# A change to a kernel

A Trainium2 kernel in raw Bass. Each change is traced through the code before it is run; then its result is given, and at the end why.

## The inputs

The reference program's inputs, by name, type and shape:

~~~text
L0_attn_hidden_states: float32 [4, 512, 512]
L0_attn_w_q_down: float32 [512, 192]
L0_attn_w_q_up_nope: float32 [192, 4096]
L0_attn_w_q_up_rope: float32 [192, 2048]
L0_attn_w_kv_down: float32 [512, 64]
L0_attn_w_k_rope: float32 [512, 64]
L0_attn_w_uk: float32 [4096, 64]
L0_attn_w_uv: float32 [4096, 64]
L0_attn_w_out: float32 [4096, 512]
L0_ffn_W_base: float32 [512, 512]
L0_ffn_b_base: float32 [512]
L0_ffn_lora_A: float32 [16, 8, 512]
L0_ffn_lora_B: float32 [16, 512, 8]
L0_ffn_router_W: float32 [16, 512]
L0_ffn_router_b: float32 [16]
L0_ffn_domain_prior: float32 [16]
L0_ffn_active: int32 [4]
~~~

## The kernel

This version passes the check below. Parts that the changes do not touch are left out, as marked.

~~~python
from contextlib import ExitStack
import numpy as np
import concourse.bass as bass
from concourse import mybir
F32 = mybir.dt.float32
F32R = mybir.dt.float32r
BF16 = mybir.dt.bfloat16
I32 = mybir.dt.int32
ALU = mybir.AluOpType
ACT = mybir.ActivationFunctionType
AX = mybir.AxisListType.X
P = 128
NB, S, D = 4, 512, 512
ST = S // P
KC = D // P
H = 32
QL, KVL, DN, DR, DV = 192, 64, 128, 64, 128
HD = KVL + DR
# ... lines 19 to 27 left out
PAIRS = H // 2
STEPS = 3 * ST
FIRST, DOWN = ST, 2 * ST
# ... lines 31 to 34 left out
UNITS = 5
BODY_PAIRS = 4
# ... lines 37 to 48 left out
HEAD_BLOCKS = 11
PT_BLOCKS = 2 * HEAD_BLOCKS
OUT_SLOT = {1: 0, 4: 1}
# ... lines 52 to 57 stand in the diff
        "L0_attn_w_kv_down", "L0_attn_w_k_rope", "L0_attn_w_uk", "L0_attn_w_uv", "L0_attn_w_out",
        "L0_ffn_W_base", "L0_ffn_b_base", "L0_ffn_lora_A", "L0_ffn_lora_B", "L0_ffn_router_W",
# ... lines 60 to 70 left out
def build(nc, hidden, w_q_down, w_q_up_nope, w_q_up_rope, w_kv_down, w_k_rope, w_uk, w_uv, w_out,
          W_base, b_base, lora_A, lora_B, router_W, router_b, domain_prior, active,
          rope_cos, rope_sin, out):
    with ExitStack() as ctx:
        def sem(name):
            return ctx.enter_context(nc.semaphore(name))
# ... lines 77 to 79 left out
        def place(name, shape, dt, at=None):
            size = int(np.prod(shape[1:])) * mybir.dt.size(dt)
            size = (size + 31) // 32 * 32
            where = cursor if at is None else at
            t = nc.alloc_sbuf_tensor_at(name, list(shape), dt, offset=where[0])
            where[0] += size
            assert where[0] <= sbuf_end, (name, where[0] - sbuf_end)
            return t
# ... lines 88 to 92 left out
        wq1_hi = place("wq1_hi", [P, H, HD], F32R)
        wq1_lo = place("wq1_lo", [P, H, HD], F32R)
        wq2 = place("wq2", [P, H, HD], F32R)
        x_sb = place("x_sb", [P, ST, D], F32)
# ... lines 97 to 116 left out
        region_a = [cursor[0]]
        wo_hi = place("wo_hi", [P, PAIRS, D], F32R)
        wo_lo = place("wo_lo", [P, PAIRS, D], F32R)
# ... lines 120 to 130 stand in the diff
        base_staging = [rb[0]]
        xT_hi = [place(f"xT_hi{i}", [P, KC, P], F32R, rb) for i in range(2)]
# ... lines 133 to 153 left out
        after_outputs = [rb[0]]
# ... lines 155 to 159 left out
        qT_lo = [place(f"qT_lo{i}", [P, 2, S], F32R, rb) for i in range(2)]
        stats = place("stats", [P, ST, 6], F32, after_outputs)
# ... lines 162 to 171 stand in the diff
        X, Z = [xz[:, 0, :] for xz in XZ], [xz[:, 1, :] for xz in XZ]
        score_ps, probT_ps = X, Z
# ... lines 174 to 180 stand in the diff
        active_in, x_in = sem("active_in"), [sem(f"x_in{t}") for t in range(ST)]
# ... lines 182 to 188 stand in the diff
        loraT_ps, lora_hi_set, lora_lo_set = sem("loraT_ps"), sem("lora_hi_set"), sem("lora_lo_set")
        upT_ps, up_hi, up_lo = sem("upT_ps"), sem("up_hi"), sem("up_lo")
        prior_eps, prior_ln, prior_set = sem("prior_eps"), sem("prior_ln"), sem("prior_set")
        down_hi_set, rope_hi_set = sem("down_hi_set"), sem("rope_hi_set")
        down_lo_set, rope_lo_set = sem("down_lo_set"), sem("rope_lo_set")
        nopeT_ps, nopeTa_set, nopeTb_set = sem("nopeT_ps"), sem("nopeTa_set"), sem("nopeTb_set")
        fold_ps, fold_hi, fold_lo = sem("fold_ps"), sem("fold_hi"), sem("fold_lo")
# ... lines 196 to 217 stand in the diff
        var_set, eps_added, rough_set = sem("var_set"), sem("eps_added"), sem("rough_set")
        newton_set, rstd_set = sem("newton_set"), sem("rstd_set")
        down_newton_set, down_rstd_set = sem("down_newton_set"), sem("down_rstd_set")
        xT_ps, xT_hi_set, xT_lo_set = sem("xT_ps"), sem("xT_hi_set"), sem("xT_lo_set")
        z_ps, logit_set, max_set, logit_exp_set = sem("z_ps"), sem("logit_set"), sem("max_set"), sem("logit_exp_set")
        sum_inv_set, alpha_set, za_set = sem("sum_inv_set"), sem("alpha_set"), sem("za_set")
        zT_ps, zT_hi_set, zT_lo_set = sem("zT_ps"), sem("zT_hi_set"), sem("zT_lo_set")
        y_done, x_updated, z_static = sem("y_done"), sem("x_updated"), sem("z_static")
        x_out = [sem(f"x_out{t}") for t in range(ST)]
        down_ps, down_set, k_cos_set, k_rot_set = sem("down_ps"), sem("down_set"), sem("k_cos_set"), sem("k_rot_set")
        ckT_ps, ckT_hi, ckT_lo = sem("ckT_ps"), sem("ckT_hi"), sem("ckT_lo")
        scores_ps, neg_max_set, prob_set = sem("scores_ps"), sem("neg_max_set"), sem("prob_set")
        inv_sum_set, prob_scaled, probT_done = sem("inv_sum_set"), sem("prob_scaled"), sem("probT_done")
        probT_by_act, probT_by_dve = sem("probT_by_act"), sem("probT_by_dve")
        pv_done = sem("pv_done")
        oT_hi_set, oT_lo_set = sem("oT_hi_set"), sem("oT_lo_set")
# ... lines 234 to 240 stand in the diff
            if s >= DOWN:
                return (Y[0], XZ[1])[s % 2]
            return (XZ[1], Y[1], Y[0])[s % 3]
# ... lines 244 to 251 left out
        def known(g, u, least):
            return not isinstance(g, int) or BODY * g + u >= least
# ... lines 254 to 257 left out
        def output_rows(u):
            p, k = u // UNITS, u % UNITS
            slots = OUT_SLOT if u < BODY else OUT_SLOT_TAIL
            return 2 * ((p + 1) % 2) + slots[k] if k in slots else None
        def oT_buffer(q):
            return 2 if q % 2 else (q // 2) % 2
        def probT_unit(v):
# ... lines 265 to 267 left out
            at = HEAD_BLOCKS * (k % 2) + k // 2
# ... lines 269 to 283 left out
        LAST_PAIR = PAIRS - 1
        with nc.Block() as block:
            @block.sync
            def _(sp):
                def sequence(b, last):
                    if not last:
                        sp.wait_ge(scores_ps, SLOTS * (b + 1))
                        for t in range(ST):
                            sp.dma_start(x_next[:, t, :], hidden[bass.ds(b + 1, 1), t * P:(t + 1) * P, :]
                                         .rearrange("a p d -> (a p) d")).then_inc(x_in[t], 16)
                    for t in range(ST):
# ... lines 295 to 306 stand in the diff
                                     .rearrange("(h d) o -> d h o", d=DV)).then_inc(out_in[j], 16)
                def load_rope():
                    sp.dma_start(rope_a[:], w_q_up_rope[0:P, :].rearrange("q (h d) -> q h d", d=DR)).then_inc(rope_in, 16)
                    for j in range(2):
                        sp.dma_start(rope_bb[64 * j:64 * j + 64, :, :],
                                     w_q_up_rope[P:QL, :].rearrange("q (h d) -> q h d", d=DR)).then_inc(rope_in, 16)
                def opening():
                    sp.dma_start(active_sb[:], active.unsqueeze(0)).then_inc(active_in, 16)
                    sp.dma_start(bias_nat[:], b_base.rearrange("(c p) -> p c", p=P),
                                 allow_slow_non_contiguous=True).then_inc(lora_in, 16)
                    sp.wait_ge(active_in, 16)
                    chosen = []
                    for e in range(NE):
                        a = sp.value_load(active_sb[0:1, e:e + 1], min_val=0, max_val=lora_A.shape[0] - 1)
                        chosen.append(a)
                        sp.dma_start(lora_nat[e * R:(e + 1) * R, :],
                                     lora_A[bass.ds(a, 1), :, :].rearrange("e r h -> (e r) h")).then_inc(lora_in, 16)
                        sp.dma_start(lora_nat[NZ + e:NZ + e + 1, :], router_W[bass.ds(a, 1), :]).then_inc(lora_in, 16)
                        sp.dma_start(up_b[:, :, e, :],
                                     lora_B[bass.ds(a, 1), :, :].rearrange("e (c p) r -> p (e c) r", p=P)
                                     ).then_inc(lora_in, 16)
                    for e, a in enumerate(chosen):
                        sp.dma_start(router_row[:, e:e + 1],
# ... lines 330 to 335 stand in the diff
                    sp.dma_start(down_nat[:, :, QL + KVL:DC],
                                 w_k_rope.rearrange("(c p) n -> p c n", p=P)).then_inc(down_in, 16)
                    sp.dma_start(nope_a[:, 16:32, :], w_q_up_nope[0:P, 16 * DN:32 * DN]
# ... lines 339 to 348 stand in the diff
                sequence(NB - 1, True)
                for t in range(ST):
                    sp.wait_ge(x_out[t], 16 * NB)
            @block.gpsimd
            def _(pool):
# ... lines 354 to 360 left out
                def rough_deviations(group, s, n):
                    pool.wait_ge(var_set, group + 1)
                    nc.gpsimd.tensor_tensor(var_eps[:, s:s + n], moments[:, s:s + n, 1],
                                            eps.broadcast_to([P, n]), ALU.add).then_inc(eps_added, 1)
                    pool.wait_ge(eps_added, group + 1)
                    nc.gpsimd.tensor_tensor(rough[:, s:s + n], var_eps[:, s:s + n],
                                            minus_half.broadcast_to([P, n]), ALU.pow).then_inc(rough_set, 1)
                def down_deviations(b, s):
                    d, at = 4 * b + s - DOWN, slice(s, s + 1)
                    group = GROUPS_0 + GROUPS * (b + 1) - ST + s - DOWN
# ... lines 371 to 386 left out
                def opening():
# ... lines 388 to 397 left out
                    pool.affine_select(out=mask[:, S - P:S], in_=mask[:, S - P:S], compare_op=ALU.is_ge, fill=MASKED,
                                       base=0, pattern=[[-1, P]], channel_multiplier=1).then_inc(mask_set, 1)
# ... lines 400 to 412 stand in the diff
                    group = GROUPS_0 + GROUPS * b
                    if end > FIRST:
                        rough_deviations(group, FIRST, ST)
                    rough_deviations(group + (1 if end > FIRST else 0), 0, 2)
# ... lines 417 to 445 left out
            def _(pe):
# ... lines 447 to 521 left out
                def transpose_nope(g, j):
                    for h in range(4):
                        nc.tensor.transpose(nopeTa_ps[j][:, h * P:(h + 1) * P],
                                            nope_a[:, 4 * g + h, :], ident[:])
                    for h in range(4):
                        last = nc.tensor.transpose(nopeTb_ps[j][:, h * 64:(h + 1) * 64],
# ... lines 528 to 565 stand in the diff
                    q_products(b + 1, 0, 0, True)
                    transpose_down(b, STEPS - 1)
# ... lines 568 to 572 left out
                def opening():
# ... lines 574 to 592 left out
                    pe.wait_ge(nope_in[0], 32)
# ... lines 594 to 596 left out
                    pe.wait_ge(uk_in, 16)
# ... lines 598 to 605 stand in the diff
                    pe.wait_ge(down_hi_set, 1)
                    pe.wait_ge(down_lo_set, 1)
                    pe.wait_ge(fold_hi, G4)
# ... lines 609 to 615 stand in the diff
                        pe.wait_ge(xT_lo_set, s - FIRST + 1)
# ... lines 617 to 619 left out
                        if s + 1 < STEPS:
                            transpose_x(-1, s + 1)
                        for i in FOLDS[s][0]:
                            fold_output(i)
# ... lines 624 to 630 stand in the diff
                    pe.wait_ge(outw_hi, PAIRS)
                    pe.wait_ge(outw_lo, PAIRS)
# ... lines 633 to 650 left out
                def q_products(b, n, half, opening):
# ... lines 652 to 656 left out
                    for tt in range(2):
                        rows = slice((2 * half + tt) * P, (2 * half + tt + 1) * P)
                        parts = ((cq_hi[:, 0, rows], cols[0]), (cq_hi[:, 0, rows], cols[1]), (cq_lo[:, 0, rows], cols[0]),
# ... lines 660 to 725 left out
                def output(b, g, p, t):
                    two = output_group(g, p)
                    first_pair = 2 * output_group(0, p)
                    n = 32 * b + 4 * two + t
                    if t == 0:
                        pe.wait_ge(oT_hi_set, 16 * b + 2 * two + 2)
                        pe.wait_ge(oT_lo_set, 16 * b + 2 * two + 2)
                    if not (isinstance(two, int) and two == 0 and t == 0):
                        pe.wait_ge(y_added, n)
                    for k in range(2):
                        last = output_products(two, oT_buffer(first_pair + k), t, k, out_ps)
                    last.then_inc(y_ps, 1)
                def output_products(two, buffer, t, k, bank):
                    rows = slice((ST - 1 - t) * P, (ST - t) * P)
# ... lines 740 to 744 left out
                def last_outputs(b):
# ... lines 746 to 753 left out
                    for t in range(ST):
                        if t == ST - 1:
                            output_products(two, oT_buffer(PAIRS - 2), t, 0, last_out_ps[t])
                        output_products(two, oT_buffer(PAIRS - 1), t, 1, last_out_ps[t]).then_inc(y_ps, 1)
                def attend(b):
                    def work(g, u):
# ... lines 760 to 762 left out
                        queries = within(g, u, UNITS * LAST_PAIR - 1)
                        n = BODY_PAIRS * g + p + 1
                        if k in (0, 2) and queries:
                            q_products(b, n, k // 2, False)
                        if k == PV_SLOT and known(g, u, UNITS):
# ... lines 768 to 777 stand in the diff
                with loop(pe, 0, NB - 1) as b:
                    attend(b)
                    steps(b, STEPS)
# ... lines 781 to 783 left out
            def _(act):
                def xT_high(b, s):
                    act.wait_ge(xT_ps, 12 * b + 8 + s + 1)
                    nc.scalar.activation(xT_hi[s % 2][:].rearrange("p c q -> p (c q)"), X[0],
                                         ACT.Copy).then_inc(xT_hi_set, 1)
# ... lines 789 to 795 left out
                def down_copies(b, s):
                    t, d = s - DOWN, 4 * (b + 1) + s - DOWN
                    act.wait_ge(k_cos_set, d + 1)
                    flat, bank = down[s % 2][:].rearrange("p a r -> p (a r)"), banks_of(s, first(b + 1))[:, 0, :]
                    nc.scalar.activation(flat[:, 0:QL], bank[:, 0:QL], ACT.Copy)
                    nc.scalar.activation(flat[:, QL:2 * P + KVL], bank[:, P:QL + KVL], ACT.Copy)
                    nc.scalar.activation(ckv[:, t, :], bank[:, QL:QL + KVL], ACT.Copy).then_inc(down_set, 1)
                def ckT_high(b, s):
                    bank = banks_of(s, first(b + 1))[:, 1, :]
                    rows = slice((s - DOWN) * P, (s - DOWN + 1) * P)
                    act.wait_ge(ckT_ps, 4 * (b + 1) + s - DOWN + 1)
                    nc.scalar.activation(cq_hi[:, :, rows], bank[:, 0:2 * P].rearrange("p (a q) -> p a q", a=2), ACT.Copy)
                    nc.scalar.activation(kT_hi[:, rows], bank[:, 2 * P:3 * P], ACT.Copy,
                                         scale=SCORE_SCALE).then_inc(ckT_hi, 1)
                def base_high(c):
# ... lines 811 to 838 stand in the diff
                    qT_high(b + 1, 0, 0, 0)
                    q_latent(b + 1, 0, 1)
                    qT_high(b + 1, 0, 1, 0)
                def opening():
                    act.dma_start(wbase_nat[:], W_base.rearrange("(c p) h -> p c h", p=P)).then_inc(ffn_in, 16)
                    for t in range(ST):
                        act.dma_start(x_sb[:, t, :], hidden[0, t * P:(t + 1) * P, :]).then_inc(x_in[t], 16)
                    act.dma_start(uk_sb[:], w_uk.rearrange("(h d) r -> d h r", d=DN)).then_inc(uk_in, 16)
# ... lines 847 to 854 left out
                    nc.scalar.activation(wb_hi[:, :, OH:W0], weights_ps[1][:, 0:KC * (NZ + NE)]
                                         .rearrange("p (c n) -> p c n", c=KC), ACT.Copy).then_inc(lora_hi_set, 1)
                    act.wait_ge(upT_ps, 1)
                    nc.scalar.activation(lora_up[:], weights_ps[0], ACT.Copy).then_inc(up_hi, 1)
                    act.wait_ge(prior_eps, 1)
                    nc.scalar.activation(prior_row, prior_raw[:], ACT.Ln).then_inc(prior_ln, 1)
                    for s in range(FIRST, DOWN):
                        if s > FIRST:
                            z_high(-1, s - 1)
# ... lines 864 to 874 stand in the diff
                    for s in range(DOWN, STEPS):
                        if s > DOWN:
                            ckT_high(-1, s - 1)
                        if s + 1 < STEPS:
# ... lines 879 to 953 left out
            def _(dve):
                def source(b, s):
                    return x_next if FIRST <= s < DOWN and not first(b + 1) else x_sb
                def row_stats(b, s, before=None):
                    if before is not None:
                        dve.wait_ge(stats_set, before)
                    if FIRST <= s < DOWN:
                        dve.wait_ge(x_in[s - FIRST], 16 * (b + 2))
                    nc.vector.bn_stats(stats[:, s % ST, :], source(b, s)[:, s % ST, :]).then_inc(stats_set, 1)
                def row_moments(s):
                    return nc.vector.bn_aggr(moments[:, s, :], stats[:, s % ST, :])
                def deviations(group, s, n, roughs):
                    at = slice(s, s + n)
                    dve.wait_ge(rough_set, roughs)
                    nc.vector.tensor_tensor(newton[:, at], rough[:, at], rough[:, at], ALU.mult).then_inc(newton_set, 1)
                    dve.wait_ge(newton_set, 3 * group + 1)
                    nc.vector.tensor_tensor(newton[:, at], newton[:, at], var_eps[:, at], ALU.mult).then_inc(newton_set, 1)
                    dve.wait_ge(newton_set, 3 * group + 2)
                    nc.vector.tensor_scalar(newton[:, at], newton[:, at], -0.5, 1.5, ALU.mult, ALU.add).then_inc(newton_set, 1)
                    dve.wait_ge(newton_set, 3 * group + 3)
                    nc.vector.tensor_tensor(rstd[:, at], newton[:, at], rough[:, at], ALU.mult).then_inc(rstd_set, 1)
                    dve.wait_ge(rstd_set, group + 1)
                def norm(b, s, start=0):
                    if s >= start + 2:
                        dve.wait_ge(xT_ps, 12 * b + 8 + s - 1)
                    nc.vector.tensor_scalar(xn[s % 2][:], source(b, s)[:, s % ST, :], moments[:, s, 0:1],
                                            rstd[:, s:s + 1], ALU.subtract, ALU.mult).then_inc(xn_set, 1)
# ... lines 981 to 1033 left out
                def ckT_low(b, s):
                    bank = banks_of(s, first(b + 1))[:, 1, :]
                    rows = slice((s - DOWN) * P, (s - DOWN + 1) * P)
# ... lines 1037 to 1043 left out
                def base_low(c):
                    dve.wait_ge(base_hi, c + 1)
                    nc.vector.tensor_tensor(wb_lo[:, c, 0:OH], weights_ps[c % 2][:, 0:OH], f32(wb_hi[:, c, 0:OH]),
                                            ALU.subtract)
                    nc.vector.tensor_tensor(wb_lo[:, c, W0:WB], weights_ps[c % 2][:, OH:D], f32(wb_hi[:, c, W0:WB]),
                                            ALU.subtract).then_inc(base_lo, 1)
                def fill_up():
                    dve.wait_ge(lora_in, 16 * (3 * NE + 1))
                    dve.wait_ge(up_zeroed, 1)
                    for j in range(2):
# ... lines 1054 to 1084 stand in the diff
                    ckT_low(b, STEPS - 1)
                    qT_low(b + 1, 0, 0, 0)
                    q_rotary(b + 1, 0, 1)
                    qT_low(b + 1, 0, 1, 0)
                def opening():
# ... lines 1090 to 1113 stand in the diff
                    dve.wait_ge(gate_in, 16 * 2 * NE)
                    nc.vector.tensor_scalar(prior_raw[:], prior_raw[:], EPS_PRIOR, None, ALU.add).then_inc(prior_eps, 1)
# ... lines 1116 to 1128 left out
                            xT_low(-1, s + 1)
                    update_rows(-1, DOWN - 2)
# ... lines 1131 to 1147 stand in the diff
                        output_lo(i)
                    for s in range(DOWN, STEPS):
                        if DOWN < s < STEPS - 1:
                            norm(-1, s + 1, FIRST)
# ... lines 1152 to 1155 left out
                        for i in FOLDS[s][0]:
                            output_lo(i)
                        key_rotary(-1, s)
                        for i in FOLDS[s][1]:
# ... lines 1160 to 1166 stand in the diff
                    for t in (2, 3):
                        row_stats(b, t)
                    xT_low(b, 0, 12 * b + 8 + (2 * ST if end > FIRST else ST))
                    row_moments(2)
                    row_moments(3).then_inc(var_set, 1)
# ... lines 1172 to 1208 left out
                def q_rotary(b, n, half):
                    m = 32 * b + 2 * n + half
                    dve.wait_ge(q_done, m + 1)
                    if not (isinstance(n, int) and n == 0 and half == 0):
                        dve.wait_ge(qT_done, m)
                    for tt in range(2):
                        t = 2 * half + tt
                        q = q_ps[:, tt * 256:(tt + 1) * 256].rearrange("p (h r) -> p h r", h=2)[:, :, KVL:HD] \
                            .rearrange("p h (k f) -> p h k f", k=2)
                        nc.vector.tensor_tensor(q_tok[:, tt, :, KVL:HD].rearrange("p h (k f) -> p h k f", k=2), q,
                                                cos_sb[:, t, :].unsqueeze(1).unsqueeze(1).broadcast_to([P, 2, 2, HALF]),
                                                ALU.mult)
                        last = nc.vector.tensor_tensor(q_sin[:, 2 * tt:2 * tt + 2, :, :], q,
                                                       sin_sb[:, t, :, :].unsqueeze(1).broadcast_to([P, 2, 2, HALF]),
                                                       ALU.mult)
                    last.then_inc(q_rot_set, 1)
                def qT_low(b, n, half, par):
                    dve.wait_ge(qT_hi_set, 32 * b + 2 * n + half + 1)
                    at = slice(half * 256, (half + 1) * 256)
# ... lines 1228 to 1237 left out
                def last_outputs(b, more):
                    count = 12 * b + 8 + (ST if more else 0)
                    for t in range(ST):
                        if t in (1, 2):
                            dve.wait_ge(stats_set, count + t)
                        add_output(b, PAIRS // 2 - 1, t, last_out_ps[t])
                        if t in (1, 2):
                            done = row_moments(t - 1)
                            if t == 2:
                                done.then_inc(var_set, 1)
# ... lines 1248 to 1254 stand in the diff
                        row_stats(b, s, count + s - FIRST if s > FIRST else None)
                        if s > FIRST:
                            row_moments(s - 1)
                    dve.wait_ge(stats_set, count + ST)
                def attend(b, more):
                    def work(g, u):
# ... lines 1261 to 1264 left out
                        n1 = BODY_PAIRS * g + p + 1
                        queries = within(g, u, UNITS * LAST_PAIR - 1)
                        if within(g, u, SLOTS - 1):
                            dve.wait_ge(scores_ps, 80 * b + BODY * g + u + 1)
                            nc.vector.memset(wait_slots[:, u % RING:u % RING + 1], 0.0)
                            for m, (_, i, c) in enumerate(MEMBERS[k]):
                                w = (i + 1) * P
                                bank = score_ps[u % 2][:, c:c + w]
                                last = nc.vector.tensor_tensor_reduce(bank, bank, mask[:, S - w:S], -1.0, HIGHEST,
                                                                      ALU.add, ALU.min, neg_max[:, u % RING, m:m + 1])
                            last.then_inc(neg_max_set, 1)
                        if known(g, u, 1) and within(g, u, SLOTS):
# ... lines 1277 to 1288 stand in the diff
                        if known(g, u, T_LAG) and within(g, u, SLOTS - 1 + T_LAG) and v % UNITS not in ACT_BANKS:
                            copy_probT(dve, nc.vector, b, g, v)
                        if output_rows(u) is not None and known(g, u, 3 * UNITS):
                            add_output(b, output_group(g, p), output_rows(u))
# ... lines 1293 to 1320 left out
~~~

## The check

Each version is built for the chip and then run in the instruction-level simulator with its race detector on. The run must end, and the outputs must be finite and agree with the reference within bounds. A version can fail by a data race, a semaphore race, a deadlock, NaN or inf, wrong values, a read of memory that it has not written, or a refusal by the build. The simulator fills memory that was never written with NaN and refuses most reads of bytes that still belong to an earlier tile. The race detector takes semaphore waits and drains, with what follows from them, as order. Queue order serves between TensorE's matmuls and transposes, except in the row-tile case below; on another engine it does not order a compute instruction's write after an earlier compute instruction's read, whatever the distance. It also counts as data races, when nothing orders them, two engines on one PSUM bank and 32-partition quadrant, reads included; two matmuls from different row tiles of one tiling mode into one bank and quadrant; and two Pool instructions in which different Q7 cores both read or both write the same 16 partitions, the cores being counted from each operand's start partition. A wait on an engine's compute instruction covers its earlier compute instructions. Most reads of SBUF or PSUM bytes last written under another tensor's name are refused, padding included.

## Change 1, to the kernel above

~~~diff
--- before.py
+++ after.py
@@ -52,6 +52,7 @@
 OUT_SLOT_TAIL = {1: 0, 2: 1}
 TAIL = UNITS + 1
 ACT_BANKS = (0, 2, 4)
+SLOTS_OUT = 4
 ACT_COPIES = (1, 1, 2, 2, 3)
 DVE_COPIES = (0, 1, 1, 2, 2)
 _INS = ["L0_attn_hidden_states", "L0_attn_w_q_down", "L0_attn_w_q_up_nope", "L0_attn_w_q_up_rope",
@@ -120,11 +121,11 @@
         region_b0 = cursor[0]
         nope_a = place("nope_a", [P, H, DN], F32, region_a)
         nope_b = place("nope_b", [64, H, DN], F32, region_a)
+        rope_a = place("rope_a", [P, H, DR], F32, region_a)
+        rope_bb = place("rope_bb", [P, H, DR], F32, region_a)
+        uk_sb = place("uk_sb", [P, H, KVL], F32, region_a)
         nopeT_a = [place(f"nopeT_a{i}", [P, 4, P], F32, region_a) for i in range(2)]
         nopeT_b = [place(f"nopeT_b{i}", [P, 4, 64], F32, region_a) for i in range(2)]
-        uk_sb = place("uk_sb", [P, H, KVL], F32, region_a)
-        rope_a = place("rope_a", [P, H, DR], F32, region_a)
-        rope_bb = place("rope_bb", [P, H, DR], F32, region_a)
         assert region_a[0] <= region_b0
         rb = [region_b0]
         xn = [place(f"xn{i}", [P, D], F32, rb) for i in range(2)]
@@ -162,10 +163,10 @@
         moments = place("moments", [P, STEPS, 2], F32, after_outputs)
         var_eps, rough, newton, rstd = (place(n, [P, STEPS], F32, after_outputs) for n in
                                         ("var_eps", "rough", "newton", "rstd"))
-        uv_nat = [place(f"uv_nat{i}", [P, 4, KVL], F32, after_outputs) for i in range(2)]
+        uv_nat = [place(f"uv_nat{i}", [P, 2, KVL], F32, after_outputs) for i in range(SLOTS_OUT)]
         assert after_outputs[0] <= after_scores[0]
         fold_staging = [after_scores[0]]
-        wout_nat = [place(f"wout_nat{i}", [P, 4, D], F32, fold_staging) for i in range(2)]
+        wout_nat = [place(f"wout_nat{i}", [P, 2, D], F32, fold_staging) for i in range(SLOTS_OUT)]
         x_next = place("x_next", [P, ST, D], F32, after_scores)
         Y = [ctx.enter_context(nc.psum_tensor(f"Y{i}", [P, 2, 512], F32)) for i in range(2)]
         XZ = [ctx.enter_context(nc.psum_tensor(f"XZ{i}", [P, 2, 512], F32)) for i in range(2)]
@@ -174,7 +175,8 @@
         o_ps, out_ps, q_ps, qT_ps = Y[0][:, 0, :], Y[0][:, 1, :], Y[1][:, 0, :], Y[1][:, 1, :]
         weights_ps = (Z[0], Y[1][:, 1, :])
         nopeTa_ps, nopeTb_ps, fold_banks = (Y[0][:, 0, :], X[0]), (Y[0][:, 1, :], Z[0]), (Y[1][:, 0, :], Y[1][:, 1, :])
-        outw_banks = (Y[0][:, 0, :], Y[0][:, 1, :], Z[0])
+        def outw_bank(i):
+            return (X[1], Z[1])[i % 2] if i < PAIRS // 2 else (Y[0][:, 0, :], Y[0][:, 1, :], Z[0])[(i - PAIRS // 2) % 3]
         last_out_ps = (Y[0][:, 1, :], Y[1][:, 0, :], Y[1][:, 1, :], Y[0][:, 0, :])
         def f32(t):
             return t.bitcast(F32)
@@ -182,7 +184,7 @@
         tables_in, ffn_in, lora_in, gate_in = sem("tables_in"), sem("ffn_in"), sem("lora_in"), sem("gate_in")
         down_in, rope_in, uk_in = sem("down_in"), sem("rope_in"), sem("uk_in")
         nope_in = [sem(f"nope_in{i}") for i in range(2)]
-        out_in = [sem(f"out_in{i}") for i in range(2)]
+        out_in = [sem(f"out_in{i}") for i in range(SLOTS_OUT)]
         ident_set, mask_set, up_zeroed, consts_set = sem("ident_set"), sem("mask_set"), sem("up_zeroed"), sem("consts_set")
         up_filled = sem("up_filled")
         baseT_ps, base_hi, base_lo = sem("baseT_ps"), sem("base_hi"), sem("base_lo")
@@ -196,22 +198,14 @@
         outw_ps, outw_hi, outw_lo = sem("outw_ps"), sem("outw_hi"), sem("outw_lo")
         stats_set = sem("stats_set")
         G4 = H // 4
-        FOLDS_FIRST = (0, 1)
-        FOLDS = {8: ((2,), (3, 4)), 9: ((5,), (6, 7)), 10: ((8,), (9, 10)), 11: ((11,), (12, 13, 14, 15))}
+        FOLDS_FIRST = (8,)
+        FOLDS = {8: ((9,), (10,)), 9: ((11,), (12,)), 10: ((13,), (14,)), 11: ((15,), ())}
         def loop(eng, start, end):
             return nc.Fori(start, end, engines=(eng.engine,), hint_back_edge=True)
         def rounds(eng, n, body):
             body(0)
             with loop(eng, 1, n) as i:
                 body(i)
-        def pipelined(eng, body, between):
-            body(0)
-            between()
-            with loop(eng, 1, G4 // 2 - 1) as i:
-                body(i)
-            body(G4 // 2 - 1)
-        def final(g):
-            return isinstance(g, int) and g == G4 - 1
         def first(i):
             return isinstance(i, int) and i == 0
         xn_set = sem("xn_set")
@@ -234,7 +228,7 @@
         q_done, q_lat_set, q_rot_set, q_tok_set = sem("q_done"), sem("q_lat_set"), sem("q_rot_set"), sem("q_tok_set")
         qT_done, qT_hi_set, qT_lo_set = sem("qT_done"), sem("qT_hi_set"), sem("qT_lo_set")
         y_ps, y_added = sem("y_ps"), sem("y_added")
-        GROUPS_0, GROUPS = 2, 3 + ST
+        GROUPS_0, GROUPS = 3, 3 + ST
         def banks_of(s, opening=False):
             if opening:
                 return (Y[1], XZ[1])[s % 2]
@@ -295,12 +289,12 @@
                         sp.wait_ge(x_updated, 8 * b + 4 + t + 1)
                         sp.dma_start(out[bass.ds(b, 1), t * P:(t + 1) * P, :].rearrange("a p d -> (a p) d"),
                                      x_sb[:, t, :]).then_inc(x_out[t], 16)
-                def load_out(i):
-                    for j in range(2):
-                        g = 2 * i + j
-                        if not first(i):
-                            sp.wait_ge(outw_ps, 2 * (g - 1))
-                        rows = bass.ds(g * (4 * DV), 4 * DV)
+                def load_out(r):
+                    for j in range(SLOTS_OUT):
+                        i = SLOTS_OUT * r + j
+                        if not first(r):
+                            sp.wait_ge(outw_ps, i - SLOTS_OUT + 1)
+                        rows = bass.ds(i * (2 * DV), 2 * DV)
                         sp.dma_start(uv_nat[j][:], w_uv[rows, :]
                                      .rearrange("(h d) r -> d h r", d=DV)).then_inc(out_in[j], 16)
                         sp.dma_start(wout_nat[j][:], w_out[rows, :]
@@ -330,6 +324,7 @@
                                      router_b[bass.ds(a, 1)].unsqueeze(0).broadcast_to([P, 1])).then_inc(gate_in, 16)
                         sp.dma_start(prior_raw[:, e:e + 1],
                                      domain_prior[bass.ds(a, 1)].unsqueeze(0).broadcast_to([P, 1])).then_inc(gate_in, 16)
+                    load_rope()
                     sp.dma_start(down_nat[:, :, 0:QL], w_q_down.rearrange("(c p) n -> p c n", p=P)).then_inc(down_in, 16)
                     sp.dma_start(down_nat[:, :, QL:QL + KVL],
                                  w_kv_down.rearrange("(c p) n -> p c n", p=P)).then_inc(down_in, 16)
@@ -339,10 +334,9 @@
                                  .rearrange("q (h d) -> q h d", d=DN)).then_inc(nope_in[1], 16)
                     sp.dma_start(nope_b[:, 16:32, :], w_q_up_nope[P:QL, 16 * DN:32 * DN]
                                  .rearrange("q (h d) -> q h d", d=DN)).then_inc(nope_in[1], 16)
-                    load_rope()
                     sp.dma_start(cos_sb[:], rope_cos).then_inc(tables_in, 16)
                     sp.dma_start(sin_sb[:], rope_sin).then_inc(tables_in, 16)
-                    rounds(sp, G4 // 2, load_out)
+                    rounds(sp, PAIRS // SLOTS_OUT, load_out)
                 opening()
                 with loop(sp, 0, NB - 1) as b:
                     sequence(b, False)
@@ -400,13 +394,18 @@
                     pool.wait_ge(consts_set, 1)
                     pool.wait_ge(ident_set, 3)
                     z_constants()
-                    rough_deviations(0, FIRST, ST)
+                    rough_deviations(0, FIRST, 1)
+                    rough_deviations(1, FIRST + 1, ST - 1)
+                    pool.wait_ge(rope_hi_set, 1)
+                    nc.gpsimd.tensor_tensor(wq2[64:P, :, KVL:HD], rope_bb[64:P, :, :], f32(wq2[64:P, :, KVL:HD]),
+                                            ALU.subtract).then_inc(rope_lo_set, 1)
+                    pool.wait_ge(rope_hi_set, 2)
+                    pool.wait_ge(rope_lo_set, 1)
+                    nc.gpsimd.tensor_tensor(wq1_lo[:, :, KVL:HD], rope_a[:], f32(wq1_hi[:, :, KVL:HD]),
+                                            ALU.subtract).then_inc(rope_lo_set, 1)
                     pool.wait_ge(down_hi_set, 1)
                     nc.gpsimd.tensor_tensor(wd_lo[:], down_nat[:], f32(wd_hi[:]), ALU.subtract).then_inc(down_lo_set, 1)
-                    rough_deviations(1, DOWN, ST)
-                    pool.wait_ge(rope_hi_set, 1)
-                    nc.gpsimd.tensor_tensor(wq1_lo[:, :, KVL:HD], rope_a[:], f32(wq1_hi[:, :, KVL:HD]),
-                                            ALU.subtract).then_inc(rope_lo_set, 1)
+                    rough_deviations(2, DOWN, ST)
                     for half in range(2):
                         halves(0, 0, half)
                 def steps(b, end):
@@ -528,38 +527,36 @@
                                                    nope_b[:, 4 * g + h, :],
                                                    ident[0:64, 0:64])
                     last.then_inc(nopeT_ps, 1)
-                def fold_query(i):
-                    for j in range(2):
-                        g = 2 * i + j
-                        if g + 1 == G4 // 2:
-                            pe.wait_ge(nope_in[1], 32)
-                        if not final(g):
-                            transpose_nope(g + 1, 1 - j)
-                        pe.wait_ge(nopeTa_set, g + 1)
-                        pe.wait_ge(nopeTb_set, g + 1)
-                        if not first(i):
-                            pe.wait_ge(fold_hi, g - 1)
-                            pe.wait_ge(fold_lo, g - 1)
-                        for h in range(4):
-                            uk = uk_sb[:, bass.ds(4 * g + h, 1), :].rearrange("p a r -> p (a r)")
-                            for c, parts in enumerate((nopeT_a[j][:, h, 0:64], nopeT_a[j][:, h, 64:P])):
-                                nc.tensor.matmul(fold_banks[j][64 * c:64 * c + 64, h * KVL:(h + 1) * KVL], parts, uk,
-                                                 start=True, stop=True, tile_position=(0, 64 * c))
-                            for c in range(2):
-                                last = nc.tensor.matmul(fold_banks[j][64 * c:64 * c + 64, 256 + h * KVL:256 + (h + 1) * KVL],
-                                                        nopeT_b[j][:, h, :], uk, start=True, stop=True,
-                                                        tile_position=(0, 64 * c))
-                        last.then_inc(fold_ps, 1)
+                def fold_query(g):
+                    j = g % 2
+                    pe.wait_ge(nopeTa_set, g + 1)
+                    pe.wait_ge(nopeTb_set, g + 1)
+                    if g >= 2:
+                        pe.wait_ge(fold_hi, g - 1)
+                        pe.wait_ge(fold_lo, g - 1)
+                    for h in range(4):
+                        uk = uk_sb[:, 4 * g + h, :]
+                        for c, parts in enumerate((nopeT_a[j][:, h, 0:64], nopeT_a[j][:, h, 64:P])):
+                            nc.tensor.matmul(fold_banks[j][64 * c:64 * c + 64, h * KVL:(h + 1) * KVL], parts, uk,
+                                             start=True, stop=True, tile_position=(0, 64 * c))
+                        for c in range(2):
+                            last = nc.tensor.matmul(fold_banks[j][64 * c:64 * c + 64, 256 + h * KVL:256 + (h + 1) * KVL],
+                                                    nopeT_b[j][:, h, :], uk, start=True, stop=True,
+                                                    tile_position=(0, 64 * c))
+                    last.then_inc(fold_ps, 1)
                 def fold_output(i):
-                    j, at = (i // 2) % 2, 2 * (i % 2)
-                    pe.wait_ge(out_in[j], 32 * (i // 4 + 1))
-                    if i >= 3:
-                        pe.wait_ge(outw_hi, i - 2)
+                    j = i % SLOTS_OUT
+                    pe.wait_ge(out_in[j], 32 * (i // SLOTS_OUT + 1))
+                    if i in (0, 1):
+                        pe.wait_ge(x_updated, ST)
+                    elif i < PAIRS // 2:
+                        pe.wait_ge(outw_lo, i - 1)
+                    elif i >= PAIRS // 2 + 3:
                         pe.wait_ge(outw_lo, i - 2)
-                    bank = outw_banks[i % 3]
+                    bank = outw_bank(i)
                     for h in range(2):
-                        last = nc.tensor.matmul(bank[64 * h:64 * h + 64, :], uv_nat[j][:, at + h, :],
-                                                wout_nat[j][:, at + h, :], start=True, stop=True, tile_position=(0, 64 * h))
+                        last = nc.tensor.matmul(bank[64 * h:64 * h + 64, :], uv_nat[j][:, h, :],
+                                                wout_nat[j][:, h, :], start=True, stop=True, tile_position=(0, 64 * h))
                     last.then_inc(outw_ps, 1)
                 def first_queries(b):
                     pe.wait_ge(x_updated, 8 * b + 4 + DOWN)
@@ -598,8 +595,15 @@
                     pe.wait_ge(zT_hi_set, ST)
                     pe.wait_ge(zT_lo_set, ST)
                     pe.wait_ge(x_updated, ST - 1)
-                    for i in range(G4 // 2):
-                        fold_query(i)
+                    for g in range(G4):
+                        if g + 1 == G4 // 2:
+                            pe.wait_ge(nope_in[1], 32)
+                        if g + 1 < G4:
+                            transpose_nope(g + 1, (g + 1) % 2)
+                        fold_query(g)
+                        if g:
+                            fold_output(g - 1)
+                    fold_output(G4 - 1)
                     transpose_x(-1, DOWN)
                     for i in FOLDS_FIRST:
                         fold_output(i)
@@ -609,7 +613,9 @@
                     pe.wait_ge(fold_lo, G4)
                     pe.wait_ge(x_updated, ST)
                     for s in range(DOWN, STEPS):
-                        if s >= DOWN + 2:
+                        if s == DOWN + 1:
+                            pe.wait_ge(outw_lo, PAIRS // 2)
+                        elif s >= DOWN + 2:
                             pe.wait_ge(ckT_hi, s - DOWN - 1)
                             pe.wait_ge(ckT_lo, s - DOWN - 1)
                         pe.wait_ge(xT_hi_set, s - FIRST + 1)
@@ -624,7 +630,7 @@
                         down_products(-1, s, 1)
                         for i in FOLDS[s][1]:
                             fold_output(i)
-                    pe.wait_ge(rope_lo_set, 1)
+                    pe.wait_ge(rope_lo_set, 2)
                     pe.wait_ge(ckT_hi, ST - 1)
                     pe.wait_ge(ckT_lo, ST - 1)
                     first_queries(-1)
@@ -768,10 +774,10 @@
                             pv(b, g, p - 1)
                         if known(g, u, T_LAG) and within(g, u, SLOTS - 1 + T_LAG):
                             transpose_probs(b, g, u - T_LAG)
+                        if output_rows(u) is not None and known(g, u, 3 * UNITS):
+                            output(b, g, p, output_rows(u))
                         if k in (1, 3) and queries:
                             q_transposes(b, n, k // 2, False)
-                        if output_rows(u) is not None and known(g, u, 3 * UNITS):
-                            output(b, g, p, output_rows(u))
                     attention((b, pe), work, TAIL)
                     last_outputs(b)
                 opening()
@@ -811,28 +817,24 @@
                     act.wait_ge(baseT_ps, c + 1)
                     nc.scalar.activation(wb_hi[:, c, 0:OH], weights_ps[c % 2][:, 0:OH], ACT.Copy)
                     nc.scalar.activation(wb_hi[:, c, W0:WB], weights_ps[c % 2][:, OH:D], ACT.Copy).then_inc(base_hi, 1)
-                def rotary_hi():
+                def rotary_hi(half):
                     act.wait_ge(rope_in, 48)
-                    nc.scalar.activation(wq2[:, :, KVL:HD], rope_bb[:], ACT.Copy)
-                    nc.scalar.activation(wq1_hi[:, :, KVL:HD], rope_a[:], ACT.Copy).then_inc(rope_hi_set, 1)
+                    where, source = ((wq2, rope_bb), (wq1_hi, rope_a))[half]
+                    nc.scalar.activation(where[:, :, KVL:HD], source[:], ACT.Copy).then_inc(rope_hi_set, 1)
                 def nopeTa_copy(g, j):
                     act.wait_ge(nopeT_ps, g + 1)
                     nc.scalar.activation(nopeT_a[j][:], nopeTa_ps[j].rearrange("p (h q) -> p h q", h=4),
                                          ACT.Copy).then_inc(nopeTa_set, 1)
-                def query_hi(i):
-                    for j in range(2):
-                        g = 2 * i + j
-                        if not final(g):
-                            nopeTa_copy(g + 1, 1 - j)
-                        act.wait_ge(fold_ps, g + 1)
-                        nc.scalar.activation(wq1_hi[:, bass.ds(4 * g, 4), 0:KVL],
-                                             fold_banks[j][:, 0:256].rearrange("p (h r) -> p h r", h=4), ACT.Copy)
-                        nc.scalar.activation(wq2[:, bass.ds(4 * g, 4), 0:KVL],
-                                             fold_banks[j][:, 256:512].rearrange("p (h r) -> p h r", h=4),
-                                             ACT.Copy).then_inc(fold_hi, 1)
+                def query_hi(g):
+                    act.wait_ge(fold_ps, g + 1)
+                    nc.scalar.activation(wq1_hi[:, 4 * g:4 * g + 4, 0:KVL],
+                                         fold_banks[g % 2][:, 0:256].rearrange("p (h r) -> p h r", h=4), ACT.Copy)
+                    nc.scalar.activation(wq2[:, 4 * g:4 * g + 4, 0:KVL],
+                                         fold_banks[g % 2][:, 256:512].rearrange("p (h r) -> p h r", h=4),
+                                         ACT.Copy).then_inc(fold_hi, 1)
                 def output_hi(i):
                     act.wait_ge(outw_ps, i + 1)
-                    nc.scalar.activation(wo_hi[:, i, :], outw_banks[i % 3], ACT.Copy).then_inc(outw_hi, 1)
+                    nc.scalar.activation(wo_hi[:, i, :], outw_bank(i), ACT.Copy).then_inc(outw_hi, 1)
                 def first_queries(b):
                     q_latent(b + 1, 0, 0)
                     ckT_high(b, STEPS - 1)
@@ -864,11 +866,19 @@
                         gate_exponentials(-1, s)
                         if s + 1 < DOWN:
                             xT_high(-1, s + 1)
+                        if s >= DOWN - 2:
+                            rotary_hi(s - DOWN + 2)
                     nopeTa_copy(0, 0)
                     z_high(-1, DOWN - 1)
                     act.wait_ge(down_in, 48)
                     nc.scalar.activation(wd_hi[:], down_nat[:], ACT.Copy).then_inc(down_hi_set, 1)
-                    pipelined(act, query_hi, rotary_hi)
+                    for g in range(G4):
+                        if g + 1 < G4:
+                            nopeTa_copy(g + 1, (g + 1) % 2)
+                        query_hi(g)
+                        if g:
+                            output_hi(g - 1)
+                    output_hi(G4 - 1)
                     xT_high(-1, DOWN)
                     for i in FOLDS_FIRST:
                         output_hi(i)
@@ -1054,31 +1064,37 @@
                         nc.vector.tensor_copy(up_nat[:, :, 64 * j:64 * j + NZ], up_b[:].rearrange("p c e r -> p c (e r)"))
                         last = nc.vector.tensor_copy(up_nat[:, :, 64 * j + NZ:64 * j + NZ + 1], bias_nat[:].unsqueeze(2))
                     last.then_inc(up_filled, 1)
-                def rotary_lo():
-                    dve.wait_ge(rope_hi_set, 1)
-                    nc.vector.tensor_tensor(wq2[64:P, :, KVL:HD], rope_bb[64:P, :, :], f32(wq2[64:P, :, KVL:HD]), ALU.subtract)
                 def nopeTb_copy(g, j):
                     dve.wait_ge(nopeT_ps, g + 1)
                     nc.vector.tensor_copy(nopeT_b[j][:], nopeTb_ps[j][:, 0:256].rearrange("p (h q) -> p h q", h=4)
                                           ).then_inc(nopeTb_set, 1)
-                def query_lo(i):
-                    for j in range(2):
-                        g = 2 * i + j
-                        if not final(g):
-                            nopeTb_copy(g + 1, 1 - j)
-                        dve.wait_ge(fold_hi, g + 1)
-                        heads = bass.ds(4 * g, 4)
-                        nc.vector.tensor_tensor(wq1_lo[:, heads, 0:KVL],
-                                                fold_banks[j][:, 0:256].rearrange("p (h r) -> p h r", h=4),
-                                                f32(wq1_hi[:, heads, 0:KVL]), ALU.subtract)
-                        nc.vector.tensor_tensor(wq2[64:P, heads, 0:KVL],
-                                                fold_banks[j][64:P, 256:512].rearrange("p (h r) -> p h r", h=4),
-                                                f32(wq2[64:P, heads, 0:KVL]), ALU.subtract).then_inc(fold_lo, 1)
+                def query_lo(g):
+                    dve.wait_ge(fold_hi, g + 1)
+                    bank, heads = fold_banks[g % 2], slice(4 * g, 4 * g + 4)
+                    nc.vector.tensor_tensor(wq1_lo[:, heads, 0:KVL], bank[:, 0:256].rearrange("p (h r) -> p h r", h=4),
+                                            f32(wq1_hi[:, heads, 0:KVL]), ALU.subtract)
+                    nc.vector.tensor_tensor(wq2[64:P, heads, 0:KVL],
+                                            bank[64:P, 256:512].rearrange("p (h r) -> p h r", h=4),
+                                            f32(wq2[64:P, heads, 0:KVL]), ALU.subtract).then_inc(fold_lo, 1)
+                def down_norms(part):
+                    if part < 2:
+                        for s in (DOWN + 2 * part, DOWN + 2 * part + 1):
+                            dve.wait_ge(x_updated, s - DOWN + 1)
+                            row_stats(-1, s)
+                    elif part == 2:
+                        dve.wait_ge(stats_set, 2 * ST)
+                        for s in range(DOWN, STEPS):
+                            last = row_moments(s)
+                        last.then_inc(var_set, 1)
+                    elif part == 3:
+                        deviations(2, DOWN, ST, 3)
+                    elif part < 6:
+                        norm(-1, DOWN + part - 4, FIRST)
                 def output_lo(i):
                     if i == 0:
-                        dve.wait_ge(rope_lo_set, 1)
+                        dve.wait_ge(rope_lo_set, 2)
                     dve.wait_ge(outw_hi, i + 1)
-                    nc.vector.tensor_tensor(wo_lo[:, i, :], outw_banks[i % 3], f32(wo_hi[:, i, :]),
+                    nc.vector.tensor_tensor(wo_lo[:, i, :], outw_bank(i), f32(wo_hi[:, i, :]),
                                             ALU.subtract).then_inc(outw_lo, 1)
                 def first_queries(b):
                     q_rotary(b + 1, 0, 0)
@@ -1090,24 +1106,29 @@
                     nc.vector.memset(f32(cq_lo[64:P, 1, :]), 0.0)
                     base_low(0)
                     base_low(1)
-                    for t in range(ST):
+                    dve.wait_ge(x_in[0], 16)
+                    nc.vector.bn_stats(stats[:, 0, :], x_sb[:, 0, :]).then_inc(stats_set, 1)
+                    base_low(2)
+                    base_low(3)
+                    dve.wait_ge(stats_set, 1)
+                    row_moments(FIRST).then_inc(var_set, 1)
+                    for t in range(1, ST):
                         dve.wait_ge(x_in[t], 16)
                         nc.vector.bn_stats(stats[:, t, :], x_sb[:, t, :]).then_inc(stats_set, 1)
-                    base_low(2)
-                    base_low(3)
+                    deviations(0, FIRST, 1, 1)
+                    norm(-1, FIRST, FIRST)
                     dve.wait_ge(stats_set, ST)
-                    for s in range(FIRST, DOWN):
+                    for s in range(FIRST + 1, DOWN):
                         last = row_moments(s)
                     last.then_inc(var_set, 1)
-                    deviations(0, FIRST, ST, 1)
-                    norm(-1, FIRST, FIRST)
-                    norm(-1, FIRST + 1, FIRST)
                     fill_up()
                     xT_low(-1, FIRST)
                     dve.wait_ge(lora_hi_set, 1)
                     nc.vector.tensor_tensor(wb_lo[:, :, OH:W0], weights_ps[1][:, 0:KC * (NZ + NE)]
                                             .rearrange("p (c n) -> p c n", c=KC), f32(wb_hi[:, :, OH:W0]),
                                             ALU.subtract).then_inc(lora_lo_set, 1)
+                    deviations(1, FIRST + 1, ST - 1, 2)
+                    norm(-1, FIRST + 1, FIRST)
                     dve.wait_ge(up_hi, 1)
                     nc.vector.tensor_tensor(lora_up[64:P, :], weights_ps[0][64:P, :], f32(lora_up[64:P, :]),
                                             ALU.subtract).then_inc(up_lo, 1)
@@ -1131,17 +1152,14 @@
                     nopeTb_copy(0, 0)
                     z_low(-1, DOWN - 1)
                     update_rows(-1, DOWN - 1)
-                    for s in range(DOWN, STEPS):
-                        dve.wait_ge(x_updated, s - DOWN + 1)
-                        row_stats(-1, s)
-                    dve.wait_ge(stats_set, 2 * ST)
-                    for s in range(DOWN, STEPS):
-                        last = row_moments(s)
-                    last.then_inc(var_set, 1)
-                    deviations(1, DOWN, ST, 2)
-                    norm(-1, DOWN, FIRST)
-                    norm(-1, DOWN + 1, FIRST)
-                    pipelined(dve, query_lo, rotary_lo)
+                    for g in range(G4):
+                        if g + 1 < G4:
+                            nopeTb_copy(g + 1, (g + 1) % 2)
+                        query_lo(g)
+                        if g:
+                            output_lo(g - 1)
+                        down_norms(g)
+                    output_lo(G4 - 1)
                     dve.wait_ge(tables_in, 32)
                     xT_low(-1, DOWN)
                     for i in FOLDS_FIRST:
@@ -1160,7 +1178,7 @@
                             output_lo(i)
                     first_queries(-1)
                 def steps(b, end):
-                    group, roughs = 2 + 3 * b, GROUPS_0 + GROUPS * b
+                    group, roughs = 3 + 3 * b, GROUPS_0 + GROUPS * b
                     norm(b, 0)
                     norm(b, 1)
                     dve.wait_ge(y_added, 32 * (b + 1))
@@ -1248,7 +1266,7 @@
                         if t < 2:
                             dve.wait_ge(y_added, 32 * b + 29 + t)
                             row_stats(b, t)
-                    deviations(2 + 3 * b, 0, 2, GROUPS_0 + GROUPS * b + (2 if more else 1))
+                    deviations(3 + 3 * b, 0, 2, GROUPS_0 + GROUPS * b + (2 if more else 1))
                 def next_stats(b):
                     count = 12 * b + 8
                     for s in range(FIRST, DOWN):
@@ -1277,12 +1295,12 @@
                             inverse_sums(b, g, u - 1)
                         if k in (2, 4) and queries:
                             qT_low(b, n1, k // 2 - 1, (p + 1) % 2)
-                        if k in (0, 2) and queries:
-                            q_rotary(b, n1, k // 2)
                         if k == 0 and known(g, u, 2 * UNITS):
                             dve.wait_ge(oT_hi_set, 16 * b + BODY_PAIRS * g + p - 1)
                             nc.vector.tensor_tensor(oT_lo[oT_buffer(p - 2)][:], o_ps, f32(oT_hi[oT_buffer(p - 2)][:]),
                                                     ALU.subtract).then_inc(oT_lo_set, 1)
+                        if k in (0, 2) and queries:
+                            q_rotary(b, n1, k // 2)
                         if last_slot and more:
                             row_moments(DOWN - 1).then_inc(var_set, 1)
                         v = u - T_LAG
~~~

### Trace

1. Hunks in order.
 - Constant `SLOTS_OUT = 4`.
 - Region A order: `rope_a`, `rope_bb`, `uk_sb` now before `nopeT_a/b`.
 - `uv_nat`, `wout_nat`: four two-head buffers for two four-head ones.
 - `outw_bank(i)`: X[1]/Z[1] for i<8, then Y[0] halves and Z[0].
 - Four `out_in` semaphores; `FOLDS_FIRST`, `FOLDS` shortened; `pipelined`, `final` removed; `GROUPS_0` 2 to 3.
 - SP: `load_out` per pair, `load_rope` earlier.
 - Pool: three rough groups, a new wq2 subtraction, `rope_lo_set` reaching 2.
 - PE: unrolled fold loop with `fold_output(g - 1)`; waits at `DOWN + 1`; `output` before `q_transposes`.
 - ACT: `rotary_hi(half)` at s=6,7; unrolled `query_hi` with `output_hi`.
 - DVE: `down_norms`, unrolled `query_lo` with `output_lo`, first row's statistics split off, group offsets +1, oT_lo before `q_rotary`.

2. Region A against wo. `region_a` starts where `wo_hi` does, so early outputs write over the staging. Bytes per partition: nope_a 0-16384, nope_b 16384-32768, rope_a 32768-40960, rope_bb to 49152, uk_sb to 57344, nopeT_a to 61440, nopeT_b to 63488. wo_hi[i] is at 2048i, wo_lo[i] at 32768+2048i. Total 63488 is unchanged.
 - wo_hi[i], i<8, covers exactly nope_a group i (4 heads x 512 bytes). `output_hi(i)` waits `outw_ps, i + 1`; the PE issues fold_output(i) after fold_query(i+1) (for i=7, after the loop), and transpose_nope(i) is earlier still. The wait covers that read.
 - wo_hi[8] onward covers nope_b, last read by transpose_nope(7); fold_output(8) follows it.
 - wo_lo[0..7] covers rope_a and rope_bb. `output_lo(0)` does `dve.wait_ge(rope_lo_set, 2)`; the Pool's second increment follows `pool.wait_ge(rope_hi_set, 2)`, so both ACT copies and both Pool subtractions are finished.
 - wo_lo[8..11] covers uk_sb and wo_lo[12..14] covers nopeT; all fold_query calls precede fold_output(8). The new placement order is what makes this overlay sound.

3. Staging slots. Could a reload overtake a read? Pair i uses slot i%4. Round 0 has no wait; in round 1, i=4, the wait is `outw_ps >= 1`, which is pair 0 done; in round 3, i=15, it is 12, pair 11 done. PE waits `32 * (i // 4 + 1)`: 32 for i=0, 128 for i=15. Two DMAs of 16 per slot per round match, and the next round's increments come after the PE's wait. Sizes are 4x2x64 against 2x4x64, the same.

4. Output banks. X[1] and Z[1] are outside the nope banks (Y[0], X[0], Z[0]) and the fold banks (Y[1]).
 - i=0,1 wait `x_updated, ST`, and zT was waited above; DVE increments x_updated to 4 before its g loop, so this can be met.
 - i=2 waits outw_lo 1, pair 0; i=7 waits 6, pair 5: same bank, two back.
 - i=8,9,10 take Y[0] and Z[0]; fold_query(7) already waited `nopeTa_set` and `nopeTb_set` 8, so their readers are through.
 - i=11 waits 9 (pair 8, same bank); i=15 waits 13 (pair 12).
 - Step s=9 writes XZ[1], which is X[1] and Z[1]: `pe.wait_ge(outw_lo, PAIRS // 2)` releases it. Step 8 uses Y[1] behind fold_hi and fold_lo 8.
 - DVE reads a bank only after `outw_hi`, so ACT and DVE do not meet in it.

5. Does the g loop deadlock? g=0: PE transposes 1, waits nopeTa/Tb 1, folds 0; ACT copies 1, does query_hi(0); DVE copies 1, query_lo(0), down_norms(0). g=1: PE transposes 2 into bank 0 (copy 0 waited), folds 1, then output 0; ACT overwrites nopeT_a[0] after fold_ps 1; DVE overwrites nopeT_b[0] after fold_hi 1, which follows it. g=2: fold_query(2) waits fold_hi/lo 1; output 1. g=3: nope_in[1] 32, two DMAs; output 2 waits outw_lo 1, given by DVE at g=1. g=7: fold_hi 6, output 6 waits outw_lo 5. All earlier events. The `rope_lo_set` 2 needed at DVE g=1 depends on ACT steps 6 and 7 and on SP loads issued after `active_in` only. No cycle.

6. Normalisation groups.
 - Group 0: bn_stats 0, `stats_set` 1, moments of row 4, var_set 1; deviations wait rough_set 1, newton 1..3, rstd 1.
 - Group 1: rows 5-7 after stats_set 4, var_set 2; newton 4..6.
 - Group 2: down_norms(0,1) raise stats_set to 8; part 2 waits `2 * ST`, var_set 3; part 3 waits rough_set 3, newton 7..9.
 - `stats` is rewritten in down_norms after reads by the same engine; rough_set 1 and 2, already waited, lie behind those reads.
 - norm(8) waits xT_ps = -12+8+7 = 3, the transpose of row 6 from xn[0]; norm(9) waits 4.
 - Later groups start at `3 + 3 * b` and GROUPS_0 3, the same shift on both sides.

7. DVE now waits `lora_hi_set` before norm of row 5. Would the PE need row 5 before the LoRA transposes? The PE lines there are left out; ACT copies LoRA before its FIRST loop, and its `xT_high(-1, s + 1)` for row 5 is inside that loop. The printed lines show no cycle; the PE order stays unseen.

8. Pool wq2 subtraction starts at partition 64, so its cores are counted from there, unlike neighbours starting at 0. Before it: rough group 1; the wait `rope_hi_set, 1` comes from ACT at s=6, after `xT_high(-1, 7)`, which needs row 7's norm and thus rough_set 2. That orders the pow. After it: `pool.wait_ge(rope_lo_set, 1)` stands before wq1_lo. Operands are all SBUF, legal for Pool; in place over identical partitions. PE waits `rope_lo_set, 2` before the first queries.

9. Attention order. DVE writes oT_lo before `q_rotary`, so q_rotary's waits on the PE no longer stand ahead of it. Is the PE's read of the old buffer covered? At p=5, k=0 it writes buffer 2 (pair 3), previously pair 1, read by output row 3 at p=4, k=4. DVE ends that same slot with `add_output`, which consumes that product in `out_ps`; its `y_ps` wait is in unseen lines, but it reads the product. That closes the reuse. oT_hi for pair p-2 comes from a pv in pair p-1, independent of this q_rotary.
 PE output at k=1 needs oT_lo from DVE's k=0 slot, and y_added from earlier slots; neither needs the q_transposes now behind it. Banks Y[0][1] and Y[1][1] differ.

10. Weighing. No fault follows from the printed lines. The riskiest new access is the early `wo_lo` write over rope staging, closed by `dve.wait_ge(rope_lo_set, 2)`, with XZ[1] reuse closed by `outw_lo, PAIRS // 2`. The remaining risk is the unseen PE opening order (a possible deadlock). The forecast is a pass.

Verdict before the run: it passes the check (chance of passing: 83 in 100).

### Result

The version passed the check. It also gave the right result on a Trainium2 chip.

## Why change 1 passed

A near version failed with a data race:

~~~text
RaceCondition: Serialization hazard (Pool instruction with Q7 core 0 reading SBUF partitions 64-79 then Pool instruction with Q7 core 4 reading SBUF partitions 64-79): the earlier instruction is Pool instruction #25 and engine Pool is only synchronized with Pool instructions through #24 when the current instruction issues; two Q7 cores both reading, or both writing, the same 16 SBUF partitions at the same time can corrupt data and hang the Pool engine (seen on trn2 hardware). Make the Pool engine wait for the earlier instruction's completion before it issues the current one.
Earlier instruction:
[cut]
~~~

From that version to this one:

~~~diff
--- before.py
+++ after.py
@@ -401,4 +401,5 @@
                                             ALU.subtract).then_inc(rope_lo_set, 1)
                     pool.wait_ge(rope_hi_set, 2)
+                    pool.wait_ge(rope_lo_set, 1)
                     nc.gpsimd.tensor_tensor(wq1_lo[:, :, KVL:HD], rope_a[:], f32(wq1_hi[:, :, KVL:HD]),
                                             ALU.subtract).then_inc(rope_lo_set, 1)
~~~

The easiest place to break was the Pool opening, where two subtractions with different start partitions now follow each other. The first works on `rope_bb[64:P, :, :]` and `wq2[64:P, :, KVL:HD]`. Its cores are counted from partition 64, so core 0 serves 64-79. The second works on `rope_a[:]` and `wq1_hi` from partition 0, so core 4 serves 64-79.

`pool.wait_ge(rope_hi_set, 2)` waits for ACT copies and says nothing of the earlier Pool subtraction. `pool.wait_ge(rope_lo_set, 1)` waits for that subtraction's own increment, and it is the only line the near version lacked. The near run's message reports core 0 and then core 4 reading 64-79, with Pool instruction #25 not yet waited for. It names no tensors, but the pair is likely these two, since the added wait between them removes the failure.

The rule comes from the check's text and the message: two Q7 cores must not both read, or both write, the same 16 partitions without a wait or an explicit Pool drain between the two instructions. The GPSIMD page of the Trainium skill supports it, stating that consecutive Pool instructions are no barrier between cores.

On the other side, the earlier `ALU.pow` starts at 0. It is ordered through `rough_set` 2, row 7's norm and transpose, and `rope_hi_set` 1.

The trace in hindsight. The forecast was right. Step 8 decided it: it saw the start at partition 64 and closed both neighbours, the later one with the wait that the near version lacked. It did not spell out core 0 against core 4, and step 10 ranked the `wo_lo` overlay as riskier.

Step 5 is false in "depends on ACT steps 6 and 7 and on SP loads issued after `active_in` only". On the Pool queue those subtractions also stand behind `rough_deviations(1, FIRST + 1, ST - 1)`, which waits for `var_set` 2. DVE gives that before its g loop, so there is still no cycle.

Step 7 rested on the left-out PE opening, and step 9 on the left-out `y_ps` wait; the pass settles both doubts for the check.

To carry over. When work moved to Pool brings together instructions whose operands start at different partitions, map the cores from each operand's start, and require a wait that covers the earlier Pool instruction, or an explicit Pool drain, wherever different cores both read or both write the same 16 partitions. A wait on another engine's semaphore counts only if its chain leads back to that instruction, to a later Pool compute instruction or to a later Pool drain.
